# A change to a kernel

A Trainium2 kernel in raw Bass. Each change is traced through the code before it is run; then its result is given, and at the end why.

## The inputs

From the reference program:

~~~python
kernel_name = 'mk_sandwich_d1_jaxref_r4_25b3a3'
~~~

The reference program's inputs, by name, type and shape:

~~~text
L0_attn_x: float32 [16, 512, 256]
L0_attn_proj_local: float32 [256, 256]
L0_attn_proj_global: float32 [256, 256]
L0_attn_Wl_in: float32 [768, 256]
L0_attn_bl_in: float32 [768]
L0_attn_Wl_out: float32 [256, 256]
L0_attn_bl_out: float32 [256]
L0_attn_Wg_in: float32 [768, 256]
L0_attn_bg_in: float32 [768]
L0_attn_Wg_out: float32 [256, 256]
L0_attn_bg_out: float32 [256]
L0_attn_fusion_w: float32 [2]
L0_attn_ln_gamma: float32 [256]
L0_attn_ln_beta: float32 [256]
L0_ffn_w_router: float32 [256, 32]
L0_ffn_w_gate: float32 [32, 256, 256]
L0_ffn_w_up: float32 [32, 256, 256]
L0_ffn_w_down: float32 [32, 256, 256]
~~~

## The kernel

This version passes the check below. Parts that the changes do not touch are left out, as marked.

~~~python
import concourse.bass as bass
from concourse import mybir
from contextlib import ExitStack
E_PARTS_Q = (0, 0, 0, 1, 1, 2)
E_PARTS_K = (0, 1, 2, 0, 1, 0)
def attention_moe_program(nc, T, x, pT_l, pT_g, winT_l, winT_g, woT_l, woT_g, bqk_l, bqk_g, bv_l, bv_g,
                          bo_l, bo_g, fusion_w, gamma, beta, w_router, w_gate, w_up, w_down, out):
    f32, bf16, u32 = mybir.dt.float32, mybir.dt.bfloat16, mybir.dt.uint32
    ALU, ACT, AX = mybir.AluOpType, mybir.ActivationFunctionType, mybir.AxisListType
    P = 128
    D = 256
    NH, HD = 16, 16
    WIN = 256
    NW = T // WIN
    E = 32
    CAP = -(-5 * T // (4 * E))
    NSLOT = E * CAP
    EPS = 1e-5
    QSCALE = 0.25
    UNITS = 24
    LU = 8
    GROUPS = 8
    NPART = 6 * HD
    KROWS = NPART + 3
    BROW = KROWS + 1
    CHUNKS = [(r, min(P, CAP - r)) for r in range(0, CAP, P)]
    NCH = len(CHUNKS)
    ROW = D + 4
    MEAN, RSTD, GATE, TOKEN = D, D + 1, D + 2, D + 3
    PIECES = [p_ for p_ in ((0, CAP // P, P), (CAP // P, 1, CAP % P)) if p_[1] * p_[2]]
    ZDMAS = 5
    ZREP = -(-NSLOT // P // ZDMAS)
    RING = 6
    def nth(w, per, k=0):
        i, c = w
        n = c * per + k + 1
        return n if i is None else i * (2 * per) + n
    def back(w, n=1):
        return (w[0], w[1] - n)
    def exists(w):
        return w[0] is not None or 0 <= w[1] < NW
    def num(w):
        return w[1] if w[0] is None else w[0] * 2 + w[1]
    def wait(eng, sem, w, per=1, k=0):
        if exists(w):
            eng.wait_ge(sem, nth(w, per, k))
# ... lines 47 to 49 left out
    slots_d = nc.dram_tensor("slots_scratch", [NSLOT, ROW], f32).ap()
    with ExitStack() as ctx:
        def sb(name, shape, dt=f32, on=ctx):
            return on.enter_context(nc.sbuf_tensor(name, shape, dt))
        def sem(name):
            return ctx.enter_context(nc.semaphore(name))
# ... lines 56 to 60 left out
        iota_e = sb("iota_e", [P, E])
        mhalf = sb("mhalf", [P, 4])
        eps2 = sb("eps2", [P, 2])
        minus1 = sb("minus1", [P, 2])
        weff = sb("weff", [P, 2, 2, 3 * D])
        wo = sb("wo", [P, 4, D])
        bqk = sb("bqk", [P, 2, 4])
        bias_row = sb("bias_row", [P, D])
        gamma_row = sb("gamma_row", [P, D])
        beta_row = sb("beta_row", [P, D])
# ... lines 71 to 78 left out
        xw = sb("xw", [P, 2, 2, D])
        xr = sb("xr", [P, 2, 2, D])
        xn = sb("xn", [P, 2, D])
        xnT = sb("xnT", [P, 2, 2, WIN])
        x32 = sb("x32", [P, 2, 512])
        rest = sb("rest", [P, 2, 512])
        parts = sb("parts", [P, 4, 3, 512], bf16)
# ... lines 86 to 93 left out
        fbuf = sb("fbuf", [P, 2, D])
        ybuf = sb("ybuf", [P, 2, D])
        xrow = sb("xrow", [P, 2, ROW])
        x1 = xrow[:, :, 0:D]
        left = sb("left", [P, 2])
        obuf = sb("obuf", [P, 2, D])
        xn2 = sb("xn2", [P, 2, D])
        xn2T = sb("xn2T", [P, 2, WIN])
        bst = sb("bst", [P, 5, 2, 6])
        mv = sb("mv", [P, 5, 2, 2])
        ve = sb("ve", [P, 5, 2])
        nm = sb("nm", [P, 5, 2])
        mr = sb("mr", [P, 5, 2])
        rstd = sb("rstd", [P, 5, 2])
        lg = sb("lg", [P, 2, E])
        top = sb("top", [P, 2, 8])
# ... lines 110 to 144 left out
        banks = [ctx.enter_context(nc.psum_tensor(f"bank{n}", [P, 512], f32)) for n in range(8)]
# ... lines 146 to 161 left out
        ln_var = [sem(f"ln_var{n}") for n in range(5)]
        ln_rstd = [sem(f"ln_rstd{n}") for n in range(5)]
        ve_made = [sem(f"ve_made{n}") for n in range(5)]
        rstd_made = [sem(f"rstd_made{n}") for n in range(5)]
        xn_ready = sem("xn_ready")
        xnT_full = sem("xnT_full")
        xnT_ready = sem("xnT_ready")
        pj_full = sem("pj_full")
        v_full = sem("v_full")
        x32_ready = sem("x32_ready")
        rest_ready = sem("rest_ready")
        mid_ready = sem("mid_ready")
        lo_ready = sem("lo_ready")
# ... lines 175 to 190 left out
        n1_ready = sem("n1_ready")
        y_scaled = sem("y_scaled")
        y_ready = sem("y_ready")
        z_ready = sem("z_ready")
        x1_ready = sem("x1_ready")
        o_norm = sem("o_norm")
        o_ready = sem("o_ready")
        o_out = sem("o_out")
        xn2_ready = sem("xn2_ready")
        x2T_full = sem("x2T_full")
# ... lines 201 to 225 left out
        TR_USES = [("mT_g", 2, mT_ready[1], 1, 0), ("op", 3, f_ready, 1, 0), ("mT_l", 1, mT_ready[0], 1, 0)]
        PJ_USES = [("x2T", 4, x2T_ready, 1, 0), ("xnT", 0, xnT_ready, 1, 0), ("lg", 4, lg_ready, 1, 0), ("p0", 0, x32_ready, 4, 0),
                   ("p1", 0, x32_ready, 4, 1), ("cs", 4, cs_read, 1, 0), ("p2", 0, x32_ready, 4, 2), ("p3", 0, x32_ready, 4, 3),
                   ("v0", 1, v_ready, 2, 0), ("v1", 1, v_ready, 2, 1)]
        AT = {"split_g": 0, "x2T": 0, "xnT": 0, "fold_g1": 2, "mT_g": 2, "lg": 2, "o_norm": 2, "p0": 3, "top": 4, "p1": 5,
              "gate": 6, "cs": 7, "op": 9, "p2": 10, "fold_l0": 11, "split_l": 12, "p3": 12, "f1": 12, "fold_l1": 14, "mT_l": 14,
              "v0": 15, "stats_y": 15, "z": 17, "norm0": 18, "fold_g0": 18, "v1": 19, "stats_x1": 19, "xn2": 21, "stats_xn2": 23}
        GROUP_AT = {3: 0, 5: 1, 7: 2, 9: 3, 13: 4, 17: 5, 21: 6}
        LAST_GROUP_AT = 1
        def wait_alone(eng, sem, value):
            if not isinstance(value, int):
                value = eng.to_reg(value)
            eng.wait_ge(const_pool, 1)
            eng.wait_ge(sem, value)
        def read_before(uses, name, s, banks_of):
            at, step = [u[0] for u in uses].index(name), s
            while True:
                at -= banks_of
                if at < 0:
                    at, step = at + len(uses), back(step)
                    if step[0] is None and step[1] < 0:
                        return None
                w = back(step, uses[at][1])
                if exists(w):
                    return uses[at][2], nth(w, uses[at][3], uses[at][4])
        def wait_read(eng, uses, name, s, banks_of):
            before = read_before(uses, name, s, banks_of)
            if before:
                eng.wait_ge(*before)
        def pj_bank(name):
            return PJ[[u[0] for u in PJ_USES].index(name) % 2]
        def steps(eng, one):
            for s in range(NW + 4):
                one((None, s), s % 2)
        def expert_turns(eng, one, tail=0):
            turns = (E - RING) // RING
            for e in range(RING):
                one((None, e))
            with eng.Fori(0, turns) as i:
                for n in range(RING):
                    one((i, RING + n))
            for e in range(RING * (turns + 1), E + tail):
                one((None, e))
        def eexists(e):
            return e[0] is not None or 0 <= e[1] < E
        def eth(e, per=1, k=0):
            i, n = e
            n = n * per + k + 1
            return n if i is None else i * (RING * per) + n
        def ering(e, size, per):
            i, n = e
            n = per * (n // size + 1)
            return n if i is None else i * (RING // size * per) + n
        def enum(e):
            return e[1] if e[0] is None else e[0] * RING + e[1]
        def alternate(w, per):
            i, n = w
            n = per * (n // 2 + 1)
            return n if i is None else i * per + n
        def stages(s):
            return [w if exists(w) else None for w in (s, back(s, 1), back(s, 2), back(s, 3), back(s, 4))]
        def q_stack(par, b, h, lo, n, rows=KROWS):
            return stack[0:rows, par, b, 0, h % 8, h // 8, lo:lo + n]
        def k_stack(par, b, h, lo, n, rows=KROWS):
            return stack[0:rows, par, b, 1, h % 8, h // 8, lo:lo + n]
        ACT_NORMS = (1, 2, 4)
        block = ctx.enter_context(nc.Block())
        @block.sync
        def _(sp):
            for b, (p_, w_) in enumerate(((pT_l, winT_l), (pT_g, winT_g))):
                sp.dma_start(pT[:, b, :, :], p_.rearrange("(c p) n -> p c n", p=P)).then_inc(w_in[b], 16)
                sp.dma_start(winT[:, b, :, :], w_.rearrange("(c p) n -> p c n", p=P)).then_inc(w_in[b], 16)
            sp.dma_start(xw[:, 1, :, :], x_w[1]).then_inc(x_in[1], 16)
            sp.dma_start(gamma_row[:, :], gamma.partition_broadcast(P)).then_inc(wo_in, 16)
            sp.dma_start(beta_row[:, :], beta.partition_broadcast(P)).then_inc(wo_in, 16)
            sp.dma_start(wr[:, :, :], w_router.rearrange("(c p) n -> p c n", p=P)).then_inc(wo_in, 16)
            sp.wait_ge(w_fold, 8)
# ... lines 303 to 310 left out
            def zero_slots(n):
                dst = slots_d.rearrange("(p g) f -> p g f", p=P)[:, n * ZREP:min((n + 1) * ZREP, NSLOT // P), :]
                sp.dma_start(dst, zeros[:, :].unsqueeze(1).to_broadcast(list(dst.shape))).then_inc(zeroed, 16)
            def expert_weights(e):
                r, before = e[1] % 3, (e[0], e[1] - 3)
                if eexists(before):
                    wait_alone(sp, gu_full, eth(before, 2, 1))
                for n in range(3):
                    if n == 2 and eexists(before):
                        wait_alone(sp, ye_full, eth(before))
                    sp.dma_start(ew[:, r, n, :, :], w_e[n][bass.ds(enum(e), 1)].rearrange("e p c f -> (e p) c f")
                                 ).then_inc((gu_in, gu_in, down_in)[n][r], 16)
            w_e = [w.rearrange("e (c p) f -> e p c f", p=P) for w in (w_gate, w_up, w_down)]
            def spread_local(j, a, par):
                for part, ready in enumerate((x32_ready, mid_ready, lo_ready)):
                    wait_alone(sp, ready, nth(a, 4, j))
                    for g in range(6):
                        if (E_PARTS_Q, E_PARTS_K)[j][g] == part:
                            sp.dma_start(stack[HD * g:HD * g + HD, par, 0, j, :, :, :].rearrange("d h t n -> d h (t n)"),
                                         parts[:, j, part, :]).then_inc(spread[j], 16)
            def spread_global(j, t, w, par):
                for part, ready in enumerate((x32_ready, mid_ready, lo_ready)):
                    wait_alone(sp, ready, nth(w, 4, 2 + j))
                    for g in range(6):
                        if (E_PARTS_Q, E_PARTS_K)[j][g] == part:
                            sp.dma_start(stack[HD * g:HD * g + HD, par, 1, j, :, t, :],
                                         parts[:, 2 + j, part, t * WIN:(t + 1) * WIN]).then_inc(spread_g[j][t], 16)
            def maxima_in(b, w, par):
                wait_alone(sp, mT_ready[b], nth(w, 1))
                sp.dma_start(stack[NPART:KROWS, par, b, 0, :, :, :].rearrange("r h t n -> r (h t) n"), mT[:, b, :]
                             ).then_inc(m_in[b], 16)
            def step(s, par):
                a, b, c, d, f = stages(s)
                ahead = back(s, -2)
                if b:
                    if d:
                        wait_alone(sp, s2_full, nth(d, UNITS, UNITS - 1))
                    spread_global(0, 1, b, 1 - par)
                    spread_global(1, 1, b, 1 - par)
                if c:
                    maxima_in(1, c, par)
                if a and (ahead[0] is not None or ahead[1] < NW):
                    wait_alone(sp, xn_ready, nth(a, 1))
                    sp.dma_start(xw[:, par, :, :], x_w[bass.ds(num(ahead), 1)].rearrange("w p q f -> (w p) q f")
                                 ).then_inc(x_in[par], 16)
                if f:
                    wait_alone(sp, o_ready, nth(f, 1))
                    sp.dma_start(out_w[bass.ds(num(f), 1)].rearrange("w p q f -> (w p) q f"), obuf[:, :, :]).then_inc(o_out, 16)
                if a:
                    if c:
                        wait_alone(sp, s2_full, nth(c, UNITS, LU - 1))
                    spread_local(0, a, par)
                    spread_local(1, a, par)
                if d:
                    if exists(back(d, 2)):
                        wait_alone(sp, x1_ready, nth(back(d, 2), 1))
                    sp.dma_start(xr[:, 1 - par, :, :], x_w[bass.ds(num(d), 1)].rearrange("w p q f -> (w p) q f")
                                 ).then_inc(xr_in[1 - par], 16)
                if b:
                    maxima_in(0, b, 1 - par)
                if a:
                    if c:
                        wait_alone(sp, s2_full, nth(c, UNITS, UNITS - 9))
                    spread_global(0, 0, a, par)
                    spread_global(1, 0, a, par)
                if s[0] is None and s[1] < 3:
                    for n in range(s[1], ZDMAS, 3):
                        zero_slots(n)
                if s[0] is None and s[1] == NW:
                    for e in range(3):
                        expert_weights((None, e))
# ... lines 382 to 385 left out
            def expert(e):
                r, before = e[1] % RING, (e[0], e[1] - RING)
                if eexists(before):
                    wait_alone(sp, oe_ready, eth(before))
                for n, (lo, m) in enumerate(CHUNKS):
                    sp.dma_start(erows[0:m, r, n, :], rows_e[bass.ds(enum(e), 1), lo:lo + m, :].rearrange("e r f -> (e r) f")
                                 ).then_inc(er_in[r], 16)
                if e[0] is not None or e[1] >= 3:
                    expert_weights(e)
# ... lines 395 to 399 left out
        def _(pool):
# ... lines 401 to 404 left out
            pool.memset(onesb[:, :], 1.0)
            pool.memset(mhalf[:, :], -0.5)
            pool.memset(eps2[:, :], EPS)
            pool.memset(minus1[:, :], -1.0)
            pool.iota(left[:, :], pattern=[[-P, 2]], base=T, channel_multiplier=-1, allow_small_or_imprecise_dtypes=True)
            pool.iota(iota_e[:, :], pattern=[[1, E]], base=0, channel_multiplier=0, allow_small_or_imprecise_dtypes=True)
            pool.drain()
# ... lines 412 to 423 left out
            pool.drain().then_inc(const_pool, 1)
            def inv_std(n, w):
                wait(pool, ln_var[n], w)
                if n in ACT_NORMS:
                    pool.tensor_tensor(nm[:, n, :], mv[:, n, :, 0], minus1[:, :], ALU.mult)
                pool.tensor_tensor(ve[:, n, :], mv[:, n, :, 1], eps2[:, :], ALU.add).then_inc(ve_made[n], 1)
                wait(pool, ve_made[n], w)
                last = pool.tensor_tensor(rstd[:, n, :], ve[:, n, :], mhalf[:, 0:2], ALU.pow)
                if n in ACT_NORMS:
                    last.then_inc(rstd_made[n], 1)
                    wait(pool, rstd_made[n], w)
                    last = pool.tensor_tensor(mr[:, n, :], nm[:, n, :], rstd[:, n, :], ALU.mult)
                last.then_inc(ln_rstd[n], 1)
            def remainder(j, a):
                wait(pool, x32_ready, a, 4, j)
                if j < 2:
                    wait(pool, mid_ready, back(a), 4, j + 2)
                else:
                    wait(pool, mid_ready, a, 4, j - 2)
                pool.tensor_tensor(rest[:, j % 2, :], x32[:, j % 2, :], parts[:, j, 0, :], ALU.subtract
                                   ).then_inc(rest_ready, 1)
            def low_part(j, a):
                wait(pool, mid_ready, a, 4, j)
                pool.tensor_tensor(parts[:, j, 2, :], rest[:, j % 2, :], parts[:, j, 1, :], ALU.subtract
                                   ).then_inc(lo_ready, 1)
            def step(s, par):
                a, b, c, d, f = stages(s)
                nxt = back(s, -1)
                if a:
                    remainder(0, a)
                if f:
                    wait(pool, o_norm, f)
                    pool.tensor_tensor(obuf[:, :, :], obuf[:, :, :], x1[:, :, :], ALU.add).then_inc(o_ready, 1)
                if a:
                    low_part(0, a)
                    remainder(1, a)
                    low_part(1, a)
                if f:
                    pool.wait_ge(zeroed, 16 * ZDMAS)
                    wait_alone(pool, slot_ready, nth(f, 1))
                    for q in range(2):
                        pool.indirect_dma_start(
                            out=slots_d, out_offset=bass.IndirectOffsetOnAxis(ap=slot_u[:, q:q + 1], axis=0),
                            in_=xrow[:, q, :], in_offset=None, bounds_check=NSLOT - 1, oob_is_err=False).then_inc(scat, 16)
                if d:
                    inv_std(1, d)
                if a:
                    remainder(2, a)
                if d:
                    wait(pool, n1_ready, d)
                    pool.tensor_tensor(ybuf[:, :, :], fbuf[:, :, :], gamma_row[:, :].unsqueeze(1).to_broadcast([P, 2, D]), ALU.mult
                                       ).then_inc(y_scaled, 1)
                    wait(pool, y_scaled, d)
                    pool.tensor_tensor(ybuf[:, :, :], ybuf[:, :, :], beta_row[:, :].unsqueeze(1).to_broadcast([P, 2, D]), ALU.add
                                       ).then_inc(y_ready, 1)
                if a:
                    low_part(2, a)
                    remainder(3, a)
                if d:
                    inv_std(2, d)
                if a:
                    low_part(3, a)
                if d:
                    wait(pool, z_ready, d)
                    if exists(back(d)):
                        pool.wait_ge(scat, nth(back(d), 32, 31))
                    wait(pool, xn2_ready, back(d))
                    pool.wait_ge(xr_in[1 - par], xr_count(d))
                    pool.tensor_tensor(x1[:, :, :], ybuf[:, :, :], xr[:, 1 - par, :, :], ALU.add).then_inc(x1_ready, 1)
                if a and (nxt[0] is not None or nxt[1] < NW):
                    inv_std(0, nxt)
                if d:
                    inv_std(3, d)
                    inv_std(4, d)
            def xr_count(d):
                i, n = d
                n = 16 * (n // 2 + 1)
                return n if i is None else i * 16 + n
# ... lines 502 to 524 left out
        def _(act):
            act.dma_start(xw[:, 0, :, :], x_w[0]).then_inc(x_in[0], 16)
            act.dma_start(fus[:, :], fusion_w.partition_broadcast(P)).then_inc(wo_in, 16)
            for b, (o_, k_, v_, c_) in enumerate(((woT_l, bqk_l, bv_l, bo_l), (woT_g, bqk_g, bv_g, bo_g))):
# ... lines 529 to 539 left out
            for b in range(2):
                for c in range(2):
# ... lines 542 to 544 left out
                    act.wait_ge(w_fold, n + 2)
                    act.activation(weff[:, b, c, 512:768], banks[n + 1][:, 0:256], ACT.Copy).then_inc(w_fold_out, 1)
                    n += 2
            def exps(u, c):
                wait(act, s2_full, c, UNITS, u)
                if u < 8:
                    wait(act, pv_full, back(c), GROUPS, 6 + u // 4)
                elif u < 16:
                    wait(act, pv_full, c, GROUPS, (u - 8) // 2)
                else:
                    wait(act, pv_full, c, GROUPS, 4 + (u - 16) // 4)
                act.activation(pt[:, u % 8, :], S2[u % 2][:, :], ACT.Exp).then_inc(p_ready, 1)
            def projected(j, a, dst):
                b, qk = j // 2, j % 2
                bank = pj_bank(f"p{j}")
                for t in range(2):
                    last = act.activation(dst[:, t * WIN:(t + 1) * WIN], bank[:, t * WIN:(t + 1) * WIN], ACT.Identity,
                                          bias=bqk[:, b, 2 * qk + t:2 * qk + t + 1], scale=QSCALE if qk == 0 else 1.0)
                return last
            def projected_high(j, a):
                wait(act, pj_full, a, 4, j)
                if exists(back(a)):
                    for landed in ([spread[j]] if j < 2 else spread_g[j - 2]):
                        act.wait_ge(landed, nth(back(a), 96, 95))
                projected(j, a, parts[:, j, 0, :])
            def projected_full(j, a):
                wait(act, rest_ready, a if j >= 2 else back(a), 4, (j - 2) % 4)
                projected(j, a, x32[:, j % 2, :]).then_inc(x32_ready, 1)
            def v_out(q, b, par):
                wait(act, v_full, b, 2, q)
                wait(act, pv_full, back(b, 2), GROUPS, GROUPS - 1)
                act.activation(v_pad[:, par, q, :, :, 0:HD],
                               pj_bank(f"v{q}")[:, :].rearrange("p (b h d) -> p b h d", b=2, d=HD), ACT.Copy
                               ).then_inc(v_ready, 1)
            def norm(n, dst, src, sem_, w):
                wait(act, ln_rstd[n], w)
                for q in range(2):
                    last = act.activation(dst[:, q, :], src[:, q, :], ACT.Identity, bias=mr[:, n, q:q + 1], scale=rstd[:, n, q:q + 1])
                last.then_inc(sem_, 1)
            def maxima_out(b, a):
                wait(act, mT_full[b], a)
                if exists(back(a)):
                    act.wait_ge(m_in[b], nth(back(a), 16, 15))
                act.activation(mT[:, b, :], TR[0:48, 0:WIN // 2].bitcast(bf16), ACT.Copy).then_inc(mT_ready[b], 1)
            def step(s, par):
                a, b, c, d, f = stages(s)
                for k in range(UNITS):
                    if c:
                        exps(k, c)
                    if f and k == AT["x2T"]:
                        wait(act, x2T_full, f)
                        act.activation(xn2T[:, :, :].rearrange("p c n -> p (c n)"), pj_bank("x2T")[:, :], ACT.Copy).then_inc(x2T_ready, 1)
                    if a and k == AT["xnT"]:
                        wait(act, xnT_full, a)
                        wait(act, v_full, back(a, 2), 2, 1)
                        act.activation(xnT[:, par, :, :].rearrange("p c n -> p (c n)"), pj_bank("xnT")[:, :], ACT.Copy
                                       ).then_inc(xnT_ready, 1)
                    if c and k == AT["mT_g"]:
                        maxima_out(1, c)
                    if f and k == AT["o_norm"]:
                        if exists(back(f)):
                            act.wait_ge(o_out, nth(back(f), 16, 15))
                        norm(4, obuf, xn2, o_norm, f)
                    for j in range(4):
                        if a and k == AT[f"p{j}"]:
                            projected_high(j, a)
                        if a and k == AT[f"p{j}"] + 1:
                            projected_full(j, a)
                    if f and k == AT["gate"]:
                        wait(act, lg_ready, f)
                        for q in range(2):
                            last = act.activation(egate[:, q, :], lg[:, q, :], ACT.Exp, bias=ntop[:, q:q + 1],
                                                  accum_out=gsum[:, q:q + 1])
                        last.then_inc(gsum_ready, 1)
                    if d and k == AT["f1"]:
                        norm(1, fbuf, fbuf, n1_ready, d)
                    if b and k == AT["mT_l"]:
                        maxima_out(0, b)
                    if d and k == AT["z"]:
                        norm(2, ybuf, ybuf, z_ready, d)
                    for q in range(2):
                        if b and k == AT[f"v{q}"]:
                            v_out(q, b, 1 - par)
            steps(act, step)
            def transposed(e):
                act.wait_ge(eT_full, eth(e))
                for c in range(2):
                    last = act.activation(eT[:, e[1] % 2, c, :], banks[c][:, 0:CAP], ACT.Copy)
                last.then_inc(eT_ready, 1)
            def expert(e):
                for m in range(2):
                    act.wait_ge(gu_full, eth(e, 2, m))
                    if eexists(back(e)):
                        act.wait_ge(h_ready, eth(back(e), 2, m))
                    act.activation(sg[:, m, :], banks[2 + 2 * m][:, 0:CAP], ACT.Silu).then_inc(sg_ready, 1)
                if eexists(back(e, -1)):
                    transposed(back(e, -1))
# ... lines 642 to 644 left out
        def _(dve):
# ... lines 646 to 654 left out
            dve.drain().then_inc(const_dve, 1)
            def stats(n, src, w):
                for q in range(2):
                    dve.bn_stats(bst[:, n, q, :], src[:, q, :])
                dve.drain()
                for q in range(2):
                    last = dve.bn_aggr(mv[:, n, q, :], bst[:, n, q, :])
                last.then_inc(ln_var[n], 1)
            def norm(n, dst, src, sem, w):
                wait(dve, ln_rstd[n], w)
                for q in range(2):
                    last = dve.tensor_scalar(dst[:, q, :], src[:, q, :], mv[:, n, q, 0:1], rstd[:, n, q:q + 1],
                                             ALU.subtract, ALU.mult)
                last.then_inc(sem, 1)
            def first_stats(w, par):
                dve.wait_ge(x_in[par], alternate(w, 16))
                stats(0, xw[:, par, :, :], w)
            def first_norm(w, par):
                wait(dve, xnT_full, back(w))
                norm(0, xn, xw[:, par, :, :], xn_ready, w)
            first_stats((None, 0), 0)
            first_norm((None, 0), 0)
            dve.wait_ge(wo_in, 16 * 40)
            dve.tensor_copy(bvb[:, :, :], bv[:, :].unsqueeze(2).to_broadcast([P, 4, P]))
            dve.reduce_max(fus_m[:, 1:2], fus[:, :], AX.X)
            dve.tensor_scalar(bqk[:, :, 0:2], bqk[:, :, 0:2], QSCALE, None, ALU.mult)
            dve.drain()
            dve.tensor_scalar(fus_m[:, 0:1], fus_m[:, 1:2], -1.0, None, ALU.mult).then_inc(fus_sem, 1)
            dve.wait_ge(fus_exp, 1)
            dve.reduce_sum(fus_m[:, 1:2], fus_e[:, :], AX.X)
# ... lines 685 to 692 left out
            dve.drain()
            dve.tensor_tensor(bias_row[:, :], bo[:, 0, :], bo[:, 1, :], ALU.add).then_inc(wo_ready, 1)
            dve.wait_ge(bias_ps, 1)
            dve.drain()
            dve.tensor_tensor(bias_row[:, :], TR[:, 0:D], bias_row[:, :], ALU.add)
            dve.drain().then_inc(const_dve, 1)
            def mid_part(j, a):
                wait(dve, rest_ready, a, 4, j)
                dve.tensor_copy(parts[:, j, 1, :], rest[:, j % 2, :]).then_inc(mid_ready, 1)
            def maximum(u, a):
                wait(dve, s1_full, a, UNITS, u)
                if u < LU:
                    dst = mx[:, 0, :, :].rearrange("p q (h t) -> p t h q", t=2)[:, u // 4, (2 * u) % 8:(2 * u) % 8 + 2, :]
                    src = S1[u % 2][:, :].rearrange("p (h q n) -> p h q n", h=2, q=2)
                else:
                    h = u - LU
                    dst = mx[:, 1, :, 2 * (h % 8) + h // 8]
                    src = S1[u % 2][:, :].rearrange("p (q n) -> p q n", q=2)
                dve.reduce_max(dst, src, AX.X).then_inc(s1_read, 1)
            def split_maxima(b, w):
                dve.drain()
                wait(dve, mT_full[b], back(w))
                dve.tensor_scalar(mparts[:, b, :, 0, :], mx[:, b, :, :], -1.0, None, ALU.mult)
                dve.drain()
                dve.scalar_tensor_tensor(mneg[:, b, :, :], mx[:, b, :, :], -1.0, mparts[:, b, :, 0, :], ALU.mult, ALU.subtract)
                dve.drain()
                dve.tensor_copy(mparts[:, b, :, 1, :], mneg[:, b, :, :])
                dve.drain()
                dve.tensor_tensor(mparts[:, b, :, 2, :], mneg[:, b, :, :], mparts[:, b, :, 1, :], ALU.subtract
                                  ).then_inc(mparts_ready[b], 1)
# ... lines 723 to 735 left out
            def fold(b, chunk, w):
                if chunk == 0:
                    wait(dve, o_full, back(w))
                dve.drain()
                dve.transpose(OnT[:, b, chunk, :], On[:, b, chunk, :]).then_inc(onT_ready[b], 1)
            def route_top(d):
                wait(dve, lg_full, d)
                wait(dve, gsum_ready, back(d))
                dve.tensor_copy(lg[:, :, :], pj_bank("lg")[:, 0:2 * E].rearrange("p (q e) -> p q e", q=2))
# ... lines 745 to 747 left out
                dve.drain()
                dve.tensor_scalar(ntop[:, :], top[:, :, 0], -1.0, None, ALU.mult).then_inc(lg_ready, 1)
                for q in range(2):
                    dve.max_index(top_i[:, q, :], top[:, q, :], lg[:, q, :])
# ... lines 752 to 758 left out
            def route_slot(d):
                wait(dve, cs_full, d)
                dve.tensor_tensor(pos[:, :, :], pj_bank("cs")[:, 0:2 * E].rearrange("p (q e) -> p q e", q=2),
                                  base[:, :].unsqueeze(1).to_broadcast([P, 2, E]), ALU.add)
                wait(dve, gsum_ready, d)
                dve.reciprocal(gate1[:, :], gsum[:, :])
                dve.drain()
                dve.tensor_tensor(base[:, :], pj_bank("cs")[:, 2 * E:3 * E], base[:, :], ALU.add).then_inc(cs_read, 1)
                dve.tensor_tensor(posh[:, :, :], pos[:, :, :], hot[:, :, :], ALU.mult)
                dve.drain()
                dve.reduce_sum(pos1[:, :], posh[:, :, :], AX.X)
                dve.drain()
                dve.tensor_scalar(okf[:, :], pos1[:, :], float(CAP), None, ALU.is_lt)
                dve.scalar_tensor_tensor(slotf[:, :], idx_f[:, :], float(CAP), pos1[:, :], ALU.mult, ALU.add)
                dve.drain()
                dve.tensor_scalar(far[:, :], okf[:, :], -float(4 * NSLOT), float(4 * NSLOT), ALU.mult, ALU.add)
                dve.tensor_copy(xrow[:, :, GATE], gate1[:, :])
                dve.tensor_copy(xrow[:, :, TOKEN], left[:, :])
                dve.drain()
                if exists(back(d)):
                    dve.wait_ge(scat, nth(back(d), 32, 31))
                dve.tensor_tensor(slot_u[:, :], slotf[:, :], far[:, :], ALU.add).then_inc(slot_ready, 1)
                dve.tensor_scalar(left[:, :], left[:, :], -float(WIN), None, ALU.add)
            def step(s, par):
                a, b, c, d, f = stages(s)
                nxt = back(s, -1)
                first = a and (nxt[0] is not None or nxt[1] < NW)
                for k in range(UNITS):
                    if c and k == AT["split_g"]:
                        split_maxima(1, c)
                    if b and k == AT["split_l"]:
                        split_maxima(0, b)
                    if f and k == AT["top"]:
                        route_top(f)
                    if c and k in GROUP_AT:
                        unfold(GROUP_AT[k], c)
                    if d and k == LAST_GROUP_AT:
                        unfold(GROUPS - 1, d)
                    if d and k == AT["fold_g1"]:
                        fold(1, 1, d)
                    for chunk in range(2):
                        if c and k == AT[f"fold_l{chunk}"]:
                            fold(0, chunk, c)
                    if c and k == AT["fold_g0"]:
                        fold(1, 0, c)
                    for j in range(4):
                        if a and k == AT[f"p{j}"] + 3:
                            mid_part(j, a)
                    if f and k == AT["cs"]:
                        route_slot(f)
                    if d and k == AT["op"] + 1:
                        wait(dve, o_full, d)
                        wait(dve, y_ready, back(d))
                        dve.tensor_tensor(fbuf[:, :, :], TR[:, :].rearrange("p (q f) -> p q f", q=2),
                                          bias_row[:, :].unsqueeze(1).to_broadcast([P, 2, D]), ALU.add).then_inc(f_ready, 1)
                        dve.drain()
                        stats(1, fbuf, d)
                    if b:
                        maximum(k, b)
                    if d and k == AT["stats_y"]:
                        wait(dve, y_ready, d)
                        stats(2, ybuf, d)
                    if first and k == AT["norm0"]:
                        first_stats(nxt, 1 - par)
                    if d and k == AT["stats_x1"]:
                        wait(dve, x1_ready, d)
                        stats(3, x1, d)
                    if first and k == AT["norm0"] + 2:
                        first_norm(nxt, 1 - par)
                    if d and k == AT["xn2"]:
                        wait(dve, x2T_full, back(d))
                        wait(dve, o_norm, back(d))
                        norm(3, xn2, x1, xn2_ready, d)
                        dve.tensor_copy(xrow[:, :, MEAN], mv[:, 3, :, 0])
                        dve.tensor_copy(xrow[:, :, RSTD], rstd[:, 3, :])
                    if d and k == AT["stats_xn2"]:
                        dve.drain()
                        stats(4, xn2, d)
            steps(dve, step)
            def norms(e):
                r = e[1] % RING
                dve.wait_ge(er_in[r], ering(e, RING, 16 * NCH))
                if eexists(back(e, RING)):
                    dve.wait_ge(oe_out[r], ering(back(e, RING), RING, 16 * NCH))
                for lo, n, m in PIECES:
                    dve.tensor_scalar(idx_e[0:m, r, lo:lo + n], erows[0:m, r, lo:lo + n, TOKEN], -1.0, float(T), ALU.mult, ALU.add)
                for n, (lo, m) in enumerate(CHUNKS):
                    last = dve.tensor_scalar(zb[0:m, r, n, :], erows[0:m, r, n, 0:D], erows[0:m, r, n, MEAN:MEAN + 1],
                                             erows[0:m, r, n, RSTD:RSTD + 1], ALU.subtract, ALU.mult)
                last.then_inc(xe_ready, 1)
            def expert(e):
# ... lines 850 to 857 left out
                if eexists(e):
                    for m in range(2):
                        dve.wait_ge(sg_ready, eth(e, 2, m))
                        dve.tensor_tensor(hT[:, e[1] % 2, m, :], banks[3 + 2 * m][:, 0:CAP], sg[:, m, :], ALU.mult).then_inc(h_ready, 1)
                if eexists(ahead):
                    norms(ahead)
                if eexists(last):
# ... lines 865 to 876 left out
                    dve.drain()
                    dve.tensor_scalar(ve_e[:, b, :], mv_e[:, b, :, 1], EPS, None, ALU.add).then_inc(ve_ready, 1)
            norms((None, 0))
            norms((None, 1))
            expert_turns(dve, expert, tail=2)
        @block.tensor
        def _(pe):
# ... lines 884 to 945 left out
            def project(j, a, s, par):
                wait_read(pe, PJ_USES, f"p{j}", s, 2)
                bank, b, qk = pj_bank(f"p{j}"), j // 2, j % 2
                for t in range(2):
                    for c in range(2):
                        last = pe.matmul(bank[:, t * WIN:(t + 1) * WIN], weff[:, b, c, qk * D + t * P:qk * D + (t + 1) * P],
                                         xnT[:, par, c, :], start=(c == 0), stop=(c == 1))
                last.then_inc(pj_full, 1)
            def project_v(q, b, s, par):
                wait_read(pe, PJ_USES, f"v{q}", s, 2)
                for c in range(2):
                    last = pe.matmul(pj_bank(f"v{q}")[:, :], xnT[:, par, c, q * P:(q + 1) * P], weff[:, :, c, 2 * D:3 * D],
                                     start=(c == 0), stop=(c == 1))
                last.then_inc(v_full, 1)
# ... lines 960 to 993 left out
            def step(s, par):
# ... lines 995 to 997 left out
                for k in range(UNITS):
                    if c:
                        scores(k, c, par)
                    if f and k == AT["x2T"]:
                        wait_read(pe, PJ_USES, "x2T", s, 2)
                        wait(pe, xn2_ready, f)
                        for n in range(4):
                            last = pe.transpose(pj_bank("x2T")[:, n * P:(n + 1) * P], xn2[:, n % 2, n // 2 * P:(n // 2 + 1) * P], ident[:, :])
                        last.then_inc(x2T_full, 1)
                    if a and k == AT["xnT"]:
                        wait_read(pe, PJ_USES, "xnT", s, 2)
                        wait(pe, xn_ready, a)
                        for n in range(4):
                            last = pe.transpose(pj_bank("xnT")[:, n * P:(n + 1) * P], xn[:, n % 2, n // 2 * P:(n // 2 + 1) * P], ident[:, :])
                        last.then_inc(xnT_full, 1)
                    if c and k in GROUP_AT:
                        values(GROUP_AT[k], c, par)
# ... lines 1015 to 1018 left out
                    if f and k == AT["lg"]:
                        wait_read(pe, PJ_USES, "lg", s, 2)
                        wait(pe, x2T_ready, f)
                        for q in range(2):
# ... lines 1023 to 1031 left out
                    if f and k == AT["cs"]:
                        wait_read(pe, PJ_USES, "cs", s, 2)
                        wait(pe, hot_ready, f)
                        bank = pj_bank("cs")
# ... lines 1036 to 1059 left out
            def transposes(e):
                if eexists(back(e)):
                    pe.wait_ge(eT_ready, eth(back(e)))
                pe.wait_ge(xe_ready, eth(e))
                for c in range(2):
                    for n, (lo, m) in enumerate(CHUNKS):
                        last = pe.transpose(banks[c][:, lo:lo + m], zb[0:m, e[1] % RING, n, c * P:(c + 1) * P], ident[0:m, 0:m])
                last.then_inc(eT_full, 1)
            def gate_up(e):
                pe.wait_ge(gu_in[e[1] % 3], ering(e, 3, 32))
                pe.wait_ge(eT_ready, eth(e))
                for m in range(2):
                    if eexists(back(e)):
                        pe.wait_ge(h_ready, eth(back(e), 2, m))
                    for n in range(2):
                        for c in range(2):
                            last = pe.matmul(banks[2 + 2 * m + n][:, 0:CAP], ew[:, e[1] % 3, n, c, m * P:(m + 1) * P], eT[:, e[1] % 2, c, :],
                                             start=(c == 0), stop=(c == 1))
                    last.then_inc(gu_full, 1)
            def down(e):
                if eexists(back(e)):
                    pe.wait_ge(ze_ready, eth(back(e)))
                pe.wait_ge(down_in[e[1] % 3], ering(e, 3, 16))
                pe.wait_ge(h_ready, eth(e, 2, 1))
                for n, (lo, m) in enumerate(CHUNKS):
                    for c in range(2):
                        last = pe.matmul(banks[6 + n // 2][0:m, n % 2 * D:(n % 2 + 1) * D], hT[:, e[1] % 2, c, lo:lo + m],
                                         ew[:, e[1] % 3, 2, c, :], start=(c == 0), stop=(c == 1))
                last.then_inc(ye_full, 1)
            def expert(e):
                if eexists(e):
                    gate_up(e)
                if eexists(back(e, -1)):
                    transposes(back(e, -1))
                if eexists(back(e)):
                    down(back(e))
# ... lines 1096 to 1098 left out
def kernel(**inputs):
# ... lines 1100 to 1106 left out
    for name, a in arrays.items():
        args[name] = nc.dram_tensor(name, a.shape, mybir.dt.from_np(a.dtype), kind="ExternalInput").ap()
    args["out"] = nc.dram_tensor("out", shape, mybir.dt.float32, kind="ExternalOutput").ap()
# ... lines 1110 to 1131 left out
~~~

## The check

Each version is built for the chip and then run in the instruction-level simulator with its race detector on. The run must end, and the outputs must be finite and agree with the reference within bounds. A version can fail by a data race, a semaphore race, a deadlock, NaN or inf, wrong values, a read of memory that it has not written, or a refusal by the build. The simulator fills memory that was never written with NaN and refuses most reads of bytes that still belong to an earlier tile.

## Change 1, to the kernel above

~~~diff
--- before.py
+++ after.py
@@ -61,6 +61,8 @@
         iota_e = sb("iota_e", [P, E])
         mhalf = sb("mhalf", [P, 4])
         eps2 = sb("eps2", [P, 2])
+        neps2 = sb("neps2", [P, 2])
+        one_eps2 = sb("one_eps2", [P, 2])
         minus1 = sb("minus1", [P, 2])
         weff = sb("weff", [P, 2, 2, 3 * D])
         wo = sb("wo", [P, 4, D])
@@ -162,6 +164,8 @@
         ln_var = [sem(f"ln_var{n}") for n in range(5)]
         ln_rstd = [sem(f"ln_rstd{n}") for n in range(5)]
         ve_made = [sem(f"ve_made{n}") for n in range(5)]
+        rstd_sq_made = sem("rstd_sq_made")
+        rstd_sq_scaled = sem("rstd_sq_scaled")
         rstd_made = [sem(f"rstd_made{n}") for n in range(5)]
         xn_ready = sem("xn_ready")
         xnT_full = sem("xnT_full")
@@ -227,9 +231,10 @@
         PJ_USES = [("x2T", 4, x2T_ready, 1, 0), ("xnT", 0, xnT_ready, 1, 0), ("lg", 4, lg_ready, 1, 0), ("p0", 0, x32_ready, 4, 0),
                    ("p1", 0, x32_ready, 4, 1), ("cs", 4, cs_read, 1, 0), ("p2", 0, x32_ready, 4, 2), ("p3", 0, x32_ready, 4, 3),
                    ("v0", 1, v_ready, 2, 0), ("v1", 1, v_ready, 2, 1)]
-        AT = {"split_g": 0, "x2T": 0, "xnT": 0, "fold_g1": 2, "mT_g": 2, "lg": 2, "o_norm": 2, "p0": 3, "top": 4, "p1": 5,
-              "gate": 6, "cs": 7, "op": 9, "p2": 10, "fold_l0": 11, "split_l": 12, "p3": 12, "f1": 12, "fold_l1": 14, "mT_l": 14,
-              "v0": 15, "stats_y": 15, "z": 17, "norm0": 18, "fold_g0": 18, "v1": 19, "stats_x1": 19, "xn2": 21, "stats_xn2": 23}
+        AT = {"split_g": 0, "x2T": 0, "xnT": 0, "fold_g1": 2, "mT_g": 2, "lg": 2, "o_norm": 2, "p0": 3, "top": 4, "p1": 5, "op": 5,
+              "mid0": 7, "gate": 8, "mid1": 9, "f1": 10, "cs": 10, "split_l": 11, "p2": 11, "fold_l0": 12, "p3": 13, "mT_l": 13,
+              "stats_y": 13, "fold_l1": 14, "z": 15, "v0": 16, "mid2": 16, "norm0": 16, "mid3": 18, "fold_g0": 18, "stats_x1": 19,
+              "v1": 19, "first_norm": 20, "xn2": 21}
         GROUP_AT = {3: 0, 5: 1, 7: 2, 9: 3, 13: 4, 17: 5, 21: 6}
         LAST_GROUP_AT = 1
         def wait_alone(eng, sem, value):
@@ -288,7 +293,7 @@
             return stack[0:rows, par, b, 0, h % 8, h // 8, lo:lo + n]
         def k_stack(par, b, h, lo, n, rows=KROWS):
             return stack[0:rows, par, b, 1, h % 8, h // 8, lo:lo + n]
-        ACT_NORMS = (1, 2, 4)
+        ACT_NORMS = (0, 1, 2, 3)
         block = ctx.enter_context(nc.Block())
         @block.sync
         def _(sp):
@@ -405,6 +410,8 @@
             pool.memset(onesb[:, :], 1.0)
             pool.memset(mhalf[:, :], -0.5)
             pool.memset(eps2[:, :], EPS)
+            pool.memset(neps2[:, :], -EPS)
+            pool.memset(one_eps2[:, :], 1.0 + EPS)
             pool.memset(minus1[:, :], -1.0)
             pool.iota(left[:, :], pattern=[[-P, 2]], base=T, channel_multiplier=-1, allow_small_or_imprecise_dtypes=True)
             pool.iota(iota_e[:, :], pattern=[[1, E]], base=0, channel_multiplier=0, allow_small_or_imprecise_dtypes=True)
@@ -434,6 +441,16 @@
                     wait(pool, rstd_made[n], w)
                     last = pool.tensor_tensor(mr[:, n, :], nm[:, n, :], rstd[:, n, :], ALU.mult)
                 last.then_inc(ln_rstd[n], 1)
+            def inv_std_again(w):
+                wait(pool, rstd_made[3], w)
+                pool.tensor_tensor(ve[:, 4, :], rstd[:, 3, :], rstd[:, 3, :], ALU.mult).then_inc(rstd_sq_made, 1)
+                wait(pool, rstd_sq_made, w)
+                pool.tensor_tensor(ve[:, 4, :], ve[:, 4, :], neps2[:, :], ALU.mult).then_inc(rstd_sq_scaled, 1)
+                wait(pool, rstd_sq_scaled, w)
+                pool.tensor_tensor(ve[:, 4, :], ve[:, 4, :], one_eps2[:, :], ALU.add).then_inc(ve_made[4], 1)
+                wait(pool, ve_made[4], w)
+                wait(pool, o_norm, back(w))
+                pool.tensor_tensor(rstd[:, 4, :], ve[:, 4, :], mhalf[:, 0:2], ALU.pow).then_inc(ln_rstd[4], 1)
             def remainder(j, a):
                 wait(pool, x32_ready, a, 4, j)
                 if j < 2:
@@ -449,15 +466,24 @@
             def step(s, par):
                 a, b, c, d, f = stages(s)
                 nxt = back(s, -1)
-                if a:
-                    remainder(0, a)
                 if f:
                     wait(pool, o_norm, f)
                     pool.tensor_tensor(obuf[:, :, :], obuf[:, :, :], x1[:, :, :], ALU.add).then_inc(o_ready, 1)
                 if a:
+                    remainder(0, a)
+                    remainder(1, a)
+                if d:
+                    inv_std(1, d)
+                if a:
                     low_part(0, a)
-                    remainder(1, a)
                     low_part(1, a)
+                if d:
+                    wait(pool, n1_ready, d)
+                    pool.tensor_tensor(ybuf[:, :, :], fbuf[:, :, :], gamma_row[:, :].unsqueeze(1).to_broadcast([P, 2, D]), ALU.mult
+                                       ).then_inc(y_scaled, 1)
+                    wait(pool, y_scaled, d)
+                    pool.tensor_tensor(ybuf[:, :, :], ybuf[:, :, :], beta_row[:, :].unsqueeze(1).to_broadcast([P, 2, D]), ALU.add
+                                       ).then_inc(y_ready, 1)
                 if f:
                     pool.wait_ge(zeroed, 16 * ZDMAS)
                     wait_alone(pool, slot_ready, nth(f, 1))
@@ -465,24 +491,12 @@
                         pool.indirect_dma_start(
                             out=slots_d, out_offset=bass.IndirectOffsetOnAxis(ap=slot_u[:, q:q + 1], axis=0),
                             in_=xrow[:, q, :], in_offset=None, bounds_check=NSLOT - 1, oob_is_err=False).then_inc(scat, 16)
-                if d:
-                    inv_std(1, d)
                 if a:
                     remainder(2, a)
                 if d:
-                    wait(pool, n1_ready, d)
-                    pool.tensor_tensor(ybuf[:, :, :], fbuf[:, :, :], gamma_row[:, :].unsqueeze(1).to_broadcast([P, 2, D]), ALU.mult
-                                       ).then_inc(y_scaled, 1)
-                    wait(pool, y_scaled, d)
-                    pool.tensor_tensor(ybuf[:, :, :], ybuf[:, :, :], beta_row[:, :].unsqueeze(1).to_broadcast([P, 2, D]), ALU.add
-                                       ).then_inc(y_ready, 1)
-                if a:
-                    low_part(2, a)
-                    remainder(3, a)
-                if d:
                     inv_std(2, d)
                 if a:
-                    low_part(3, a)
+                    remainder(3, a)
                 if d:
                     wait(pool, z_ready, d)
                     if exists(back(d)):
@@ -490,11 +504,15 @@
                     wait(pool, xn2_ready, back(d))
                     pool.wait_ge(xr_in[1 - par], xr_count(d))
                     pool.tensor_tensor(x1[:, :, :], ybuf[:, :, :], xr[:, 1 - par, :, :], ALU.add).then_inc(x1_ready, 1)
+                if a:
+                    low_part(2, a)
                 if a and (nxt[0] is not None or nxt[1] < NW):
                     inv_std(0, nxt)
+                if a:
+                    low_part(3, a)
                 if d:
                     inv_std(3, d)
-                    inv_std(4, d)
+                    inv_std_again(d)
             def xr_count(d):
                 i, n = d
                 n = 16 * (n // 2 + 1)
@@ -570,6 +588,9 @@
             def projected_full(j, a):
                 wait(act, rest_ready, a if j >= 2 else back(a), 4, (j - 2) % 4)
                 projected(j, a, x32[:, j % 2, :]).then_inc(x32_ready, 1)
+            def mid_part(j, a):
+                wait(act, rest_ready, a, 4, j)
+                act.activation(parts[:, j, 1, :], rest[:, j % 2, :], ACT.Copy).then_inc(mid_ready, 1)
             def v_out(q, b, par):
                 wait(act, v_full, b, 2, q)
                 wait(act, pv_full, back(b, 2), GROUPS, GROUPS - 1)
@@ -581,6 +602,15 @@
                 for q in range(2):
                     last = act.activation(dst[:, q, :], src[:, q, :], ACT.Identity, bias=mr[:, n, q:q + 1], scale=rstd[:, n, q:q + 1])
                 last.then_inc(sem_, 1)
+            def first_norm(w, par):
+                wait(act, xnT_full, back(w))
+                norm(0, xn, xw[:, par, :, :], xn_ready, w)
+            def norm_again(w):
+                wait(act, ln_rstd[4], w)
+                for q in range(2):
+                    last = act.activation(obuf[:, q, :], xn2[:, q, :], ACT.Copy, scale=rstd[:, 4, q:q + 1])
+                last.then_inc(o_norm, 1)
+            first_norm((None, 0), 0)
             def maxima_out(b, a):
                 wait(act, mT_full[b], a)
                 if exists(back(a)):
@@ -604,12 +634,14 @@
                     if f and k == AT["o_norm"]:
                         if exists(back(f)):
                             act.wait_ge(o_out, nth(back(f), 16, 15))
-                        norm(4, obuf, xn2, o_norm, f)
+                        norm_again(f)
                     for j in range(4):
                         if a and k == AT[f"p{j}"]:
                             projected_high(j, a)
                         if a and k == AT[f"p{j}"] + 1:
                             projected_full(j, a)
+                        if a and k == AT[f"mid{j}"]:
+                            mid_part(j, a)
                     if f and k == AT["gate"]:
                         wait(act, lg_ready, f)
                         for q in range(2):
@@ -622,6 +654,11 @@
                         maxima_out(0, b)
                     if d and k == AT["z"]:
                         norm(2, ybuf, ybuf, z_ready, d)
+                    if a and exists(back(a, -1)) and k == AT["first_norm"]:
+                        first_norm(back(a, -1), 1 - par)
+                    if d and k == AT["xn2"]:
+                        wait(act, x2T_full, back(d))
+                        norm(3, xn2, x1, xn2_ready, d)
                     for q in range(2):
                         if b and k == AT[f"v{q}"]:
                             v_out(q, b, 1 - par)
@@ -660,20 +697,10 @@
                 for q in range(2):
                     last = dve.bn_aggr(mv[:, n, q, :], bst[:, n, q, :])
                 last.then_inc(ln_var[n], 1)
-            def norm(n, dst, src, sem, w):
-                wait(dve, ln_rstd[n], w)
-                for q in range(2):
-                    last = dve.tensor_scalar(dst[:, q, :], src[:, q, :], mv[:, n, q, 0:1], rstd[:, n, q:q + 1],
-                                             ALU.subtract, ALU.mult)
-                last.then_inc(sem, 1)
             def first_stats(w, par):
                 dve.wait_ge(x_in[par], alternate(w, 16))
                 stats(0, xw[:, par, :, :], w)
-            def first_norm(w, par):
-                wait(dve, xnT_full, back(w))
-                norm(0, xn, xw[:, par, :, :], xn_ready, w)
             first_stats((None, 0), 0)
-            first_norm((None, 0), 0)
             dve.wait_ge(wo_in, 16 * 40)
             dve.tensor_copy(bvb[:, :, :], bv[:, :].unsqueeze(2).to_broadcast([P, 4, P]))
             dve.reduce_max(fus_m[:, 1:2], fus[:, :], AX.X)
@@ -696,9 +723,6 @@
             dve.drain()
             dve.tensor_tensor(bias_row[:, :], TR[:, 0:D], bias_row[:, :], ALU.add)
             dve.drain().then_inc(const_dve, 1)
-            def mid_part(j, a):
-                wait(dve, rest_ready, a, 4, j)
-                dve.tensor_copy(parts[:, j, 1, :], rest[:, j % 2, :]).then_inc(mid_ready, 1)
             def maximum(u, a):
                 wait(dve, s1_full, a, UNITS, u)
                 if u < LU:
@@ -801,9 +825,6 @@
                             fold(0, chunk, c)
                     if c and k == AT["fold_g0"]:
                         fold(1, 0, c)
-                    for j in range(4):
-                        if a and k == AT[f"p{j}"] + 3:
-                            mid_part(j, a)
                     if f and k == AT["cs"]:
                         route_slot(f)
                     if d and k == AT["op"] + 1:
@@ -823,17 +844,10 @@
                     if d and k == AT["stats_x1"]:
                         wait(dve, x1_ready, d)
                         stats(3, x1, d)
-                    if first and k == AT["norm0"] + 2:
-                        first_norm(nxt, 1 - par)
                     if d and k == AT["xn2"]:
-                        wait(dve, x2T_full, back(d))
-                        wait(dve, o_norm, back(d))
-                        norm(3, xn2, x1, xn2_ready, d)
+                        wait(dve, ln_rstd[3], d)
                         dve.tensor_copy(xrow[:, :, MEAN], mv[:, 3, :, 0])
                         dve.tensor_copy(xrow[:, :, RSTD], rstd[:, 3, :])
-                    if d and k == AT["stats_xn2"]:
-                        dve.drain()
-                        stats(4, xn2, d)
             steps(dve, step)
             def norms(e):
                 r = e[1] % RING
~~~

### Trace

1. Hunks in order.
 - New SBUF tiles `neps2` and `one_eps2`, `[P, 2]` fp32 each.
 - New semaphores `rstd_sq_made` and `rstd_sq_scaled`.
 - `AT` is rescheduled: `op` 9→5, `cs` 7→10, `gate` 6→8, `f1` 12→10, `z` 17→15, `norm0` 18→16, new `mid0..3` and `first_norm`; `stats_xn2` is gone.
 - `ACT_NORMS` becomes `(0, 1, 2, 3)`, touching `nm`, `mr`, `rstd_made`.
 - Two Pool memsets.
 - `inv_std_again` on Pool touches `ve[4]`, `rstd[4]`, `ln_rstd[4]`.
 - The Pool `step` is reordered.
 - ACT gains `mid_part`, `first_norm`, `norm_again` and norm 3.
 - DVE loses `norm`, `first_norm`, `mid_part` and `stats(4, ...)`; at `xn2` it waits only on `ln_rstd[3]`.

2. New tiles. `pool.memset(neps2[:, :], -EPS)` and the `one_eps2` memset precede the Pool drain, and only Pool reads these tiles. The two tiles hold 16 bytes per partition. Two more semaphores are added. No operand is in PSUM. Closed by the drain after the memsets.

3. Arithmetic of the second norm. `ve[4]` becomes `rstd3*rstd3`, then `* -EPS`, then `+ 1 + EPS`. The normalised row has variance v·rstd² = 1 − EPS·rstd², so adding EPS gives exactly this expression, and its mean is zero up to rounding. `norm_again` scales by `rstd[4]` with no bias. Finite and right.

4. `inv_std_again` waits. `wait(pool, rstd_made[3], w)` needs 3 in `ACT_NORMS`, which now holds. Each of `rstd_sq_made`, `rstd_sq_scaled`, `ve_made[4]` rises once per window and each wait expects w+1. `rstd[4]` is overwritten after `wait(pool, o_norm, back(w))`, so ACT's earlier read is over. At the end of step s, w = s−3 and back(w) = s−4 = f, whose `o_norm` comes at ACT k=2 of that step. No cycle.

5. Bank order in `PJ_USES`: x2T 0, xnT 0, lg 2, p0 3, p1 5, cs 10, p2 11, p3 13, v0 16, v1 19. The list order is kept. p3 reuses the bank of cs and needs `cs_read` from DVE k=10, before PE k=13. TR: mT_g 2, op 5, mT_l 13, again in list order. The PE body around op and mT_l is partly left out.

6. Can Pool and ACT lock each other in a middle step? Pool order: obuf add (ACT k=2), remainder 0 and 1 (ACT k=4, 6), `inv_std(1)` (DVE k=6), low 0 and 1 (ACT k=7, 9), n1 (ACT k=10), slot (DVE k=10), remainder 2 (ACT k=12), `inv_std(2)` (DVE k=13), remainder 3 (ACT k=14), z (ACT k=15), low 2 (k=16), `inv_std(0)` (DVE k=16), low 3 (k=18), `inv_std(3)` (DVE k=19). In return ACT f1 at 10 wants `ln_rstd[1]`, z at 15 wants `ln_rstd[2]`, `first_norm` at 20 wants `ln_rstd[0]`, xn2 at 21 wants `ln_rstd[3]`. Every producer sits earlier. No deadlock from the printed lines.

7. `rest` and `parts`. Remainder 2 writes `rest[0]` after low 0 on Pool and after `mid_ready` of j=0, now raised by ACT. Counts stay 0, 1, 2, 3 per step on ACT and Pool. `parts[:, j, 1]` is rewritten only after ACT's `projected_high` waited for the landed spreads of the last window. Closed by `act.wait_ge(landed, nth(back(a), 96, 95))`.

8. Removed waits on `xn2`. ACT keeps `wait(act, x2T_full, back(d))` before writing. The `o_norm` wait went, but `norm_again` now reads `xn2` on ACT itself at k=2, and Pool waits for `o_norm` of f before `inv_std(1, d)`, whose `ln_rstd[1]` ACT waits for at f1, k=10, ahead of k=21. Its read of ACT's own earlier write is covered at k=0 by `x2T_full`, since PE transposes only after `xn2_ready`. Pool rewrites x1 only after `xn2_ready` of back(d). Ordered.

9. `rstd[0]` and `mr[0]`, now read by ACT. Pool rewrites them in step a after `remainder(0, a)`, which waits on `x32_ready` of a. That comes from ACT after `first_norm(a)`. In step 0 this also holds. Ordered.

10. `mv[:, 0]`: DVE writes it, Pool reads it in `nm` and `ve`. Formerly DVE ran `first_norm`, whose `wait(dve, ln_rstd[n], w)` told DVE that Pool had finished reading. Both that wait and DVE's `rest_ready` waits are removed. What now orders the next `bn_aggr` after Pool's read?
 - Step 3 and later: DVE waits `y_ready` of d at k=13, which Pool raises after the previous step's `inv_std(0)`. Ordered.
 - Step 1: `maximum(k, b)` waits `s1_full` of window 0. The global stacks go through `spread_global(1, ...)`, which wants `lo_ready` of j=3, and `low_part(3, a)` comes after `inv_std(0, nxt)` on Pool. The PE waits are left out, but by k=15 this should order it, and step 2 likewise.
 - Step 0: b, c, d, f are all None. DVE's only work is `first_stats((None, 1), 1)` at k=16, whose wait is `dve.wait_ge(x_in[1], 16)`. That load is issued by sync in its preamble with no wait on anything computed.

11. Can the DVE preamble supply the order for step 0? After `first_stats((None, 0), 0)` its printed waits are `wo_in`, `fus_exp` and `bias_ps`. `wo_in` counts DMAs. `fus_exp` by its name is ACT's fusion exponential, ahead of `bias_ps` from PE's preamble. ACT's `first_norm((None, 0), 0)`, the new consumer of `ln_rstd[0]`, raises `xn_ready`, which PE waits on only in step 0 at xnT. Nothing from there reaches DVE before its k=16. The eight DVE lines between `reduce_sum` and the `bo` sum are left out, as are PE's and Pool's preambles; a wait there could order it, but none is printed.

12. So for window 1, `dve.bn_aggr(mv[:, 0, q, :], ...)` writes the bytes that Pool's `nm` and `ve` instructions of window 0 read, and no printed chain joins the two. The Trainium skill's architecture page says the engines run in parallel and synchronise only through semaphores, so Pool being early in time is not an order. `ln_var[0]` itself is monotonic and raises no semaphore race.

13. Remaining places. `mv[1]` is rewritten after `y_ready` of back(d); `mv[2]` after `y_ready` of d; `mv[3]` after `x1_ready` of d: all reach past Pool's last read. `xw` is reloaded after `xn_ready`, now raised by ACT, and the stats read is earlier through `ln_var` and `ln_rstd`. `xrow` MEAN and RSTD still follow `x1_ready`, and `rstd[3]` follows `ln_rstd[3]`.

14. Weighing. The arithmetic, counts, bank order and the Pool/ACT schedule hold. The one open pair is `mv[:, 0]` in step 0, where moving `first_norm` and `mid_part` off DVE took its printed waits on Pool. It arises on every run as an unordered pair, though values would likely be right in time. The forecast is a data race, with doubt left by the unprinted preamble lines.

Verdict before the run: it fails with a data race (chance of passing: 30 in 100).

### Result

The version failed with a data race.

~~~text
RaceCondition: Single-core race (core 0)
WRITE(mv) without proper synchronization with prior op READ(mv) which is Pool instruction #25, but this WRITE is only synchronized with Pool instructions through #4.
Prior Instruction I-3352 :  PL TensorTensor wait:S[ln_var0]>=1 out=[dt.float32@nm_set:[[10, 128], [1, 2]]] in=[dt.float32@mv_set:[[20, 128], [2, 2]], dt.float32@minus1_set:[[2, 128], [1, 2]]] op=AluOpType.mult 
Current Instruction I-11049 : DVE BNStatsAggregate out=[dt.float32@mv_set:[[20, 128], [1, 2]]] in=[dt.float32@bst_set:[[60, 128], [1, 6]]] 
~~~

## Trying a fix

Step 10 found this: Pool instruction #25, I-3352, is `nm`'s read of `mv` behind `ln_var0 >= 1`; DVE's I-11049 is the `bn_aggr` write, ordered only past Pool's #4. A repair must give `first_stats` a wait for the previous window's `ln_rstd[0]`.

~~~diff
--- before.py
+++ after.py
@@ -700,4 +700,5 @@
             def first_stats(w, par):
                 dve.wait_ge(x_in[par], alternate(w, 16))
+                wait(dve, ln_rstd[0], back(w))
                 stats(0, xw[:, par, :, :], w)
             first_stats((None, 0), 0)
~~~

`ln_rstd[0]` rises on Pool's last instruction of `inv_std(0, w)`, after both reads of `mv`, so each later `bn_aggr` is ordered. Window 0 skips the wait because `back(w)` does not exist. Pool raises the count for window s before or during step s - 1, from statistics DVE made earlier, so no cycle appears. The other `mv` rows keep their chains. A second fault in the reordered steps or behind left-out lines remains possible. Chance of passing: 82 in 100.

The patched version failed with a data race.

~~~text
RaceCondition: Single-core race (core 0)
WRITE(rest) without proper synchronization with prior op READ(rest) which is Pool instruction #31, but this WRITE is only synchronized with Pool instructions through #30.
Prior Instruction I-3363 :  PL TensorTensor wait:S[mid_ready]>=1 out=[dt.bfloat16@parts_set+1024:[[6144, 128], [1, 512]]] in=[dt.float32@rest_set:[[1024, 128], [1, 512]], dt.bfloat16@parts_set+512:[[6144, 128], [1, 512]]] op=AluOpType.subtract  update:S[lo_ready]++1
Current Instruction I-3368 :  PL TensorTensor wait:S[mid_ready]>=1 out=[dt.float32@rest_set:[[1024, 128], [1, 512]]] in=[dt.float32@x32_set:[[1024, 128], [1, 512]], dt.bfloat16@parts_set+3072:[[6144, 128], [1, 512]]] op=AluOpType.subtract  update:S[rest_ready]++1
~~~

### A second try, on top of the first

The first fault is gone: another that it hid now shows. I-3363, Pool's #31, is `low_part(0, a)`, reading `rest[0]`; I-3368 is `remainder(2, a)`, overwriting it behind `mid_ready >= 1`. The kernel ran `remainder(1)` between the two low parts, so `mid_ready` of j = 1 proved `low_part(0)` complete. The new Pool order puts `remainder(1)` first, and knowledge stops at #30. Step 7 took program order for completion. `remainder(1)` of the next window has the same slip against `low_part(3)`, now behind `inv_std(0, nxt)`: in the early steps no printed wait covers it. A repair must prove complete the low part that last read the slot. `lo_ready` supplies that, and ACT's read too, since `low_part` first waits for its `mid_ready`.

~~~diff
--- before.py
+++ after.py
@@ -455,7 +455,7 @@
                 wait(pool, x32_ready, a, 4, j)
                 if j < 2:
-                    wait(pool, mid_ready, back(a), 4, j + 2)
+                    wait(pool, lo_ready, back(a), 4, j + 2)
                 else:
-                    wait(pool, mid_ready, a, 4, j - 2)
+                    wait(pool, lo_ready, a, 4, j - 2)
                 pool.tensor_tensor(rest[:, j % 2, :], x32[:, j % 2, :], parts[:, j, 0, :], ALU.subtract
                                    ).then_inc(rest_ready, 1)
~~~

Counts carry over: `lo_ready` rises four times a window in the order of j, as `mid_ready` does, so the same indices name the right low part. Each awaited low part stands earlier in Pool's program, so no cycle arises. Later increments come from Pool itself, in order. ACT's reads of `rest` stay covered through `low_part`. What remains is a further same-engine pair on Pool or ACT, or a bound missed by the second norm. Chance of passing: 80 in 100.

The patched version passed the check.

The pass confirms both waits together; the `j < 2` line was never tested alone, and the patched version was not run on a chip. The wait on `ln_rstd[0]` cures by adding real order between DVE and Pool; the waits on `lo_ready` add the order of Pool against itself that the check asks for. The first try's "must" is false: `ve_made[0]` would serve, since it rises on Pool's last read of `mv[:, 0]`; `ln_rstd[0]` asks slightly more. The unchanged kernel too refilled `rest` only after the low part had completed, so the patch gives up nothing that the kernel had.

## Why change 1 failed

The Trainium skill's architecture page gives the rule: engines synchronise only through semaphores. DVE's own `first_norm` wait had protected `mv[:, 0]`. A chip has that unordered pair too; whether its timing would ever expose it is not run.

The second rule: for the check, issue order on Pool alone does not prove completion. By the skill's GPSIMD page each core finishes its share of one instruction before it starts its share of the next, and the hazard is between different cores. Both instructions of this pair start at partition 0 and cover the same partitions, so the same core serves each partition in both. For this pair the wait satisfies the check; it does not remove a hazard that the page describes.

The trace in hindsight. The forecast was right, and the first message bears out its cause. Step 10 decided it, with steps 11 and 12. The result settles the doubt in step 11: the left-out preamble lines hold no wait that carries DVE past Pool #4. Step 10's ordering for steps 1 and 2 rested on left-out PE lines and stays unsettled, but the patched version's wait covers those windows as well. Step 5 left part of the TR order to unseen lines.

The trace missed the second fault. Step 7 put remainder 2 "after low 0 on Pool" by program order, and step 14 called `mv[:, 0]` "the one open pair". The first run stopped at that pair and hid the one on `rest`.

To carry over. When a consumer moves to another engine, list the waits that leave the old engine, and check whether one of them was also what kept that engine's next write behind a third engine's read. Test the first pipeline step separately, where the later stages and their waits do not exist. When instructions of one engine are reordered, check which wait between them proved the earlier one complete.
